# A change to a kernel

A Trainium2 kernel in raw Bass. Each change is traced through the code before it is run; then its result is given, and at the end why.

## The inputs

From the reference program:

~~~python
kernel_name = 'mk_decoder_preln_d2_seqx_r8_04e0b0'
~~~

The reference program's inputs, by name, type and shape:

~~~text
x: float32 [1, 1024, 128]
ctx_768: float32 [1, 6404, 96]
mask_BxS2_bf1: bool [1, 6404]
L0_attn_qkv_w: float32 [384, 128]
L0_attn_q_norm_w: float32 [128]
L0_attn_k_norm_w: float32 [128]
L0_attn_lr_proj_w: float32 [12, 128]
L0_attn_lr_proj_b: float32 [12]
L0_attn_w0: float32 [4, 64, 32]
L0_attn_w1: float32 [4, 32, 64]
L0_attn_w2: float32 [4, 64, 32]
L0_xattn_Wq: float32 [128, 128]
L0_xattn_bq: float32 [128]
L0_xattn_Wk: float32 [96, 128]
L0_xattn_bk: float32 [128]
L0_xattn_Wv: float32 [96, 128]
L0_xattn_bv: float32 [128]
L0_xattn_Wo: float32 [128, 128]
L0_xattn_bo: float32 [128]
L0_ffn_router_w: float32 [160, 128]
L0_ffn_expert_bias: float32 [160]
L0_ffn_w_gate: float32 [160, 64, 128]
L0_ffn_w_down: float32 [160, 128, 64]
L0_ffn_w_gate_shared: float32 [64, 128]
L0_ffn_w_down_shared: float32 [128, 64]
L1_attn_in_proj_w: float32 [128, 512]
L1_attn_conv_w: float32 [256, 4]
L1_attn_conv_b: float32 [256]
L1_attn_x_proj_w: float32 [256, 40]
L1_attn_dt_proj_w: float32 [8, 256]
L1_attn_dt_proj_b: float32 [256]
L1_attn_A_log: float32 [256, 16]
L1_attn_D: float32 [256]
L1_attn_out_proj_w: float32 [256, 128]
L1_attn_ln_g: float32 [128]
L1_attn_ln_b: float32 [128]
L1_xattn_g_norm: float32 [128]
L1_xattn_Wq: float32 [128, 512]
L1_xattn_Wkv: float32 [96, 1024]
L1_xattn_null_kv: float32 [2, 64]
L1_xattn_q_scale: float32 [64]
L1_xattn_k_scale: float32 [64]
L1_xattn_Wo: float32 [512, 128]
L1_xattn_g_out: float32 [128]
L1_ffn_router_gate: float32 [8, 128]
L1_ffn_w_gate: float32 [8, 512, 128]
L1_ffn_router_up: float32 [8, 128]
L1_ffn_w_up: float32 [8, 512, 128]
L1_ffn_router_down: float32 [8, 512]
L1_ffn_w_down: float32 [8, 128, 512]
~~~

## The kernel

This version passes the check below. Parts that the changes do not touch are left out, as marked.

~~~python
import numpy as np
import concourse.bass as bass
from concourse import mybir
from contextlib import ExitStack
P = 128
TOKENS = 1024
TILES = TOKENS // P
D = 128
HALF = TOKENS // 2
F32 = mybir.dt.float32
BF16 = mybir.dt.bfloat16
FP16 = mybir.dt.float16
# ... lines 13 to 19 left out
        self.engine, self.semaphore, self.count, self.turn = engine, semaphore, 0, 0
# ... lines 21 to 31 left out
        ins = nc.vector.bn_stats(stats[:, t, :], x[:, t, :])
    step(ins)
    for t in range(TILES):
        ins = nc.vector.bn_aggr(moments[:, t, :], stats[:, t, :])
# ... lines 36 to 39 left out
        ins = nc.vector.tensor_scalar(out[:, t, :], x[:, t, :], moments[:, t, 0:1], rstd[:, t:t + 1],
                                      ALU.subtract, ALU.mult)
# ... lines 42 to 68 left out
def load_far_queries(engine, k, d, u, loaded):
    hg, cols = u // 2, slice(HALF * (u % 2), HALF * (u % 2) + HALF)
    rows = d.q0_dram[64 * hg:64 * hg + 64, :, cols]
    for b, part in enumerate(QM_PARTS):
# ... lines 73 to 75 left out
def load_near_queries(engine, k, d, u, loaded):
    hg, cols = u // 2, slice(HALF * (u % 2), HALF * (u % 2) + HALF)
    rows = d.q0_dram[64 * hg:64 * hg + 64, :, cols]
    for r, part in QS_ROWS:
# ... lines 80 to 103 left out
def opening_stage(nc, k, d):
    with ExitStack() as ctx:
        sb = lambda name, shape, dt=F32: ctx.enter_context(nc.sbuf_tensor("a_" + name, shape, dt))
        ps = lambda name, shape: ctx.enter_context(nc.psum_tensor("a_" + name, shape, F32))
        sem = lambda name: k.semaphore("a_" + name)
# ... lines 109 to 166 left out
        inverted, masked = sem("inverted"), sem("masked")
        summed, rooted, kn_done, lo_done, k0_split, split = [
            sem(n) for n in ("summed", "rooted", "kn_done", "lo_done", "k0_split", "split")]
# ... lines 170 to 188 left out
        INVERT_AT = {at: slice(1664 * b, 1664 * b + 1664) for b, at in enumerate((0, 6, 19, 32))}
        REST = slice(INVERT_AT[0].stop, KVP)
# ... lines 191 to 196 left out
        with nc.Block() as block:
            @block.sync
            def _(sp):
# ... lines 200 to 225 left out
                near, first_keys = slice(0, 4), slice(0, FIRST_KEYS)
# ... lines 227 to 270 left out
            def _(e):
# ... lines 272 to 278 left out
                def context():
                    for tick in range(TICKS):
# ... lines 281 to 283 left out
                        if 0 <= t < KVT:
                            part = lambda i: k0_parts[t // 2 % 2][:, i, P * (t % 2):P * (t % 2) + P]
                            e.wait_ge(k0_done, t + 1)
                            finish(G.tensor_tensor(kr[:], kf[:], part(0), ALU.subtract), split)
                            finish(G.tensor_tensor(part(1), kr[:], zeros[:, 0:P], ALU.add), split)
                            finish(G.tensor_tensor(kf[:], kr[:], part(1), ALU.subtract), split)
# ... lines 290 to 335 left out
            def _(e):
                ACTIVATE = nc.scalar.activation
                def invert(tick):
                    row = real[CTX:CTX + 1, INVERT_AT[tick]]
                    ACTIVATE(row, row, ACT.Copy, scale=-1.0, bias=1.0).then_inc(inverted, 1)
# ... lines 341 to 462 left out
                for j in range(2):
                    e.wait_ge(s_q, j + 1)
                    cols = slice(512 * j, 512 * j + 512)
# ... lines 466 to 473 left out
            def _(e):
# ... lines 475 to 541 left out
                def query_forward(c, p):
# ... lines 543 to 546 left out
                    for w, cols in ((0, slice(0, 256)), (2, slice(256, 512))):
# ... lines 548 to 646 left out
            def _(e):
                step = Steps(e, dve)
                V = nc.vector
                def context():
                    def mask_chunk(n):
                        if n == 6:
                            e.wait_ge(spread_rest, 16)
                        if n in (0, 6, 13, 19):
                            e.wait_ge(inverted, (0, 6, 13, 19).index(n) + 1)
# ... lines 656 to 662 left out
                    for tick in range(TICKS):
                        yield
                        t = tick - 3
                        if 0 <= t < KVT:
                            s, cols = t // 2 % 2, slice(P * (t % 2), P * (t % 2) + P)
# ... lines 668 to 758 left out
                def query_products(c, p):
                    cols = slice(256 * p, 256 * p + 256)
# ... lines 761 to 864 left out
                for j in range(2):
                    cols = slice(HALF * j, HALF * j + HALF)
# ... lines 867 to 875 left out
    bank = [i % 3 if i < n - 1 or i % 3 else 1 for i in range(n)]
# ... lines 877 to 879 left out
KEY_BLOCKS = [slice(4 * 496 * b, min(4 * 496 * (b + 1), KVP)) for b in range(4)]
EXPERTS, INTER0, TOP0, SCALE0 = 160, 64, 8, 2.5
def xattn0_stage(nc, k, d):
    with ExitStack() as ctx:
        sb = lambda name, shape, dt=F32: ctx.enter_context(nc.sbuf_tensor("x_" + name, shape, dt))
        ps = lambda name, shape: ctx.enter_context(nc.psum_tensor("x_" + name, shape, F32))
        sem = lambda name: k.semaphore("x_" + name)
# ... lines 887 to 889 left out
        wo = sb("wo", [P, 2, P])
# ... lines 891 to 902 left out
        o_sb, on = sb("o_sb", [P, 512]), sb("on", [P, 512])
        sums, recip = sb("sums", [P, 512]), sb("recip", [P, 512])
# ... lines 905 to 916 left out
        psO = ps("O", [P, 512])
# ... lines 918 to 920 left out
        FAR_BLOCKS = [slice(KVP // 4 * b, KVP // 4 * (b + 1)) for b in range(4)]
# ... lines 922 to 933 left out
        o_copied, s_mm, s_copied, inverted, on_done, y_mm, y_done = [
            sem(n) for n in ("o_copied", "s_mm", "s_copied", "inverted", "on_done", "y_mm", "y_done")]
        f_load, to_pow, from_pow, f_xn, f_tr, f_xT = [
            sem(n) for n in ("f_load", "to_pow", "from_pow", "f_xn", "f_tr", "f_xT")]
        f_logits, f_biased, f_shares, f_comb, c_tr, c_copied, r_copied, c_stored = [
            sem(n) for n in ("f_logits", "f_biased", "f_shares", "f_comb", "c_tr", "c_copied", "r_copied", "c_stored")]
# ... lines 940 to 943 left out
        UNITS = 4
# ... lines 945 to 973 left out
        with nc.Block() as block:
            @block.sync
            def _(sp):
# ... lines 977 to 980 left out
                near, far = slice(0, 4), slice(4, 8)
# ... lines 982 to 988 left out
                for dst, src in ((wo[:], d.x0_wo), (sum_rows[:], d.sum_rows)):
# ... lines 990 to 997 left out
                for u in range(UNITS):
# ... lines 999 to 1007 left out
                    for t in range(0, TILES0, 2):
# ... lines 1009 to 1011 left out
                            sp.wait_ge(pv, TILES0 * (before // LOADS_IN_UNIT)
                                       + min(2 * (before % LOADS_IN_UNIT) + 2, TILES0))
                        i = 2 * (g % 2)
                        sp.dma_start(values[:, i:i + n, :], d.v0_dram[:, t:t + n, P * hg:P * hg + P])\
                            .then_inc(v_loaded[g % 2], 16)
                        if 2 <= g < 2 + 4 * (len(K_ROWS) + 1):
                            load_far_piece(g - 2)
                        if u == UNITS - 1 and t == STORE_AT:
                            sp.wait_ge(c_copied, 1)
                            sp.dma_start(d.comb_dram[0:P, 0:HALF], combT[:, 0, :]).then_inc(c_stored, 16)
                            sp.wait_ge(r_copied, 1)
                            sp.dma_start(d.comb_dram[P:EXPERTS, 0:HALF], combT[0:EXPERTS - P, 1, :])\
                                .then_inc(c_stored, 16)
                sp.wait_ge(c_stored, 32)
            @block.gpsimd
            def _(e):
                nc.gpsimd.memset(maxima[:], LOWEST).then_inc(consts, 1)
                e.wait_ge(consts, 1)
                for u in range(UNITS):
# ... lines 1031 to 1040 stand in the diff
                    e.wait_ge(m_tr, u + 1)
                    if u:
                        e.wait_ge(m_placed, 48 * u)
                    nc.scalar.activation(mrow[:], psM[2 * entry % 3][0:48, 0:P], ACT.Copy).then_inc(m_row, 1)
                def copy_output(u):
                    e.wait_ge(pv, TILES0 * (u + 1))
                    if u:
                        e.wait_ge(on_done, u)
                    nc.scalar.activation(o_sb[:], psO[:], ACT.Copy).then_inc(o_copied, 1)
                def copy_sums(u, entry):
                    e.wait_ge(s_mm, u + 1)
                    if u:
                        e.wait_ge(inverted, 4 * u)
                    nc.scalar.activation(sums[:], psM[2 * entry % 3][:], ACT.Copy).then_inc(s_copied, 1)
                for n in range(3 * EARLY):
                    e.wait_ge(pre_mm, 2 * n + 2)
                    if n >= 4:
                        e.wait_ge(pre_merged, n - 3)
# ... lines 1059 to 1075 left out
                def routing():
# ... lines 1077 to 1083 left out
                    nc.scalar.activation(combT[:, 0, :], psM[0][:], ACT.Copy).then_inc(c_copied, 1)
# ... lines 1085 to 1102 left out
            def _(e):
                T = nc.tensor
                e.wait_ge(k.q_first, 16 * (len(QM_PARTS) + len(QS_ROWS)))
                def maximum(u, pair, banks, done):
                    c, h, qt = pair_place(pair)
                    for j in range(2):
                        r = slice(64 * j, 64 * j + 64)
# ... lines 1110 to 1127 left out
                def weigh(u, t):
                    n, g = TILES0 * u + t, LOADS_IN_UNIT * u + t // 2
                    e.wait_ge(exped, 2 * n + 2)
                    if t % 2 == 0:
                        e.wait_ge(v_loaded[g % 2], 16 * (g // 2 + 1))
                    if u and t == 0:
                        e.wait_ge(o_copied, u)
                    i = 2 * (g % 2) + t % 2
                    for j in range(4):
                        ins = T.matmul(psO[32 * j:32 * j + 32, :], values[:, i, 32 * j:32 * j + 32],
                                       probs[:, n % 2, j, :], start=(t == 0), stop=(t == TILES0 - 1),
                                       skip_group_check=True)
                    ins.then_inc(pv, 1)
                def place_maxima(u, entry):
                    e.wait_ge(m_ready, u + 1)
                    T.transpose(free_banks(entry)[0][0:48, 0:P], mpf[:].rearrange("p a b -> p (a b)"), ident[:])\
                        .then_inc(m_tr, 1)
                def sum_up(u, entry):
                    e.wait_ge(o_copied, u + 1)
                    T.matmul(free_banks(entry)[0][:], sum_rows[:], o_sb[:], start=True, stop=True).then_inc(s_mm, 1)
                def project(u, entry):
# ... lines 1149 to 1154 stand in the diff
                def use_banks(u, kind, entry, pair_unit, pair):
                    if kind == "max":
                        next_maximum(pair_unit, pair, entry)
                    elif kind == "place":
                        place_maxima(u + 1, entry)
                    elif kind == "sums":
                        sum_up(u - 1, entry)
                    else:
                        project(u - 1, entry)
                def routing():
                    e.wait_ge(f_xn, 1)
                    e.wait_ge(y_done, UNITS - 1)
                    for t in range(4):
                        ins = T.transpose(psM[0][:, P * t:P * t + P], xn[:, t, :], ident[:])
                    ins.then_inc(f_tr, 1)
                    yield
                    e.wait_ge(f_load, 32)
                    e.wait_ge(f_xT, 1)
# ... lines 1173 to 1224 left out
                e.wait_ge(c_copied, 1)
# ... lines 1226 to 1229 left out
            def _(e):
# ... lines 1231 to 1295 left out
                def add_output(u, entry):
                    e.wait_ge(y_mm, u + 1)
                    xs = x[:, 4 * (u % 2):4 * (u % 2) + 4, :].rearrange("p t f -> p (t f)")
                    if u >= 2:
                        e.wait_ge(y_done, u - 1)
                    V.tensor_tensor(xs, xs, psM[2 * entry % 3][:], ALU.add).then_inc(y_done, 1)
                def invert(u, part):
                    e.wait_ge(s_copied, u + 1)
                    if u:
                        e.wait_ge(on_done, u)
                    cols = slice(P * part, P * part + P)
                    V.reciprocal(recip[:, cols], sums[:, cols]).then_inc(inverted, 1)
# ... lines 1308 to 1316 left out
                for u in range(UNITS):
                    for t in range(TILES0):
                        for kind, entry, pair_unit, pair in in_tile.get((u, t), ()):
# ... lines 1320 to 1325 left out
                            else:
                                add_output(u - 1, entry)
                                pass_on(y_done, u, entry)
# ... lines 1329 to 1371 left out
                e.wait_ge(y_done, UNITS)
# ... lines 1373 to 1375 left out
def moe0_stage(nc, k, d):
    with ExitStack() as ctx:
        sb = lambda name, shape, dt=F32: ctx.enter_context(nc.sbuf_tensor("f_" + name, shape, dt))
        sem = lambda name: k.semaphore("f_" + name)
# ... lines 1380 to 1403 left out
        s_comb, c_tr, c_copied, r_copied, c_stored = [sem(n) for n in ("comb", "c_tr", "c_copied", "r_copied", "c_stored")]
# ... lines 1405 to 1410 left out
        out_copied, out_tr, added = sem("out_copied"), sem("out_tr"), sem("added")
# ... lines 1412 to 1419 left out
        def turns(engine, body, second_front, first_tail):
            for c in range(OPEN_TURNS):
                body(0, c, c * ITEMS, False, second_front)
            with engine.Fori(OPEN_TURNS, TURNS - 1) as c:
# ... lines 1424 to 1427 left out
            with engine.Fori(CLOSE_TURNS, TURNS - 1) as c:
                body(1, c, c * ITEMS + PAIRS, False, None)
            body(1, TURNS - 1, PAIRS + (TURNS - 1) * ITEMS, True, None)
        with nc.Block() as block:
            @block.sync
            def _(sp):
# ... lines 1434 to 1441 left out
                def store_rows(h):
                    cols = slice(HALF * h, HALF * h + HALF)
                    sp.wait_ge(c_copied, 1)
# ... lines 1445 to 1461 left out
                with sp.Fori(0, OPEN_TURNS) as c:
                    load_turn(c * ITEMS, c * PAIRS_IN_TURN + PAIRS_IN_TURN, 0)
                store_rows(1)
                with sp.Fori(OPEN_TURNS, TURNS - 1) as c:
# ... lines 1466 to 1468 left out
                with sp.Fori(0, TURNS - 1) as c:
                    load_turn(c * ITEMS + PAIRS, c * PAIRS_IN_TURN + PAIRS_IN_TURN, 1)
            @block.gpsimd
            def _(e):
                mine = slice(4, 8)
# ... lines 1474 to 1476 left out
            def _(e):
# ... lines 1478 to 1483 left out
                def front():
                    h, cols = 1, slice(HALF, TOKENS)
# ... lines 1486 to 1494 left out
                    A(combT[:, 0, cols], banks[0][:], ACT.Copy).then_inc(c_copied, 1)
# ... lines 1496 to 1500 left out
                def body(h, c, n, last, pieces):
# ... lines 1502 to 1512 left out
            def _(e):
# ... lines 1514 to 1544 left out
                def tail(h):
                    e.wait_ge(out_copied, h + 1)
                    e.wait_ge(c_copied, 1)
                    for t in range(4):
                        cols = slice(HALF * h + P * t, HALF * h + P * t + P)
# ... lines 1550 to 1558 left out
                def down(h, i, n, pair, last):
                    e.wait_ge(hidden_done, n + (1 + HID0))
                    T.matmul(out_ps[h][:], weights[:, pair, P:2 * P],
                             hidden[:, i % ITEM_SLOTS, :], start=False, stop=last, skip_group_check=True).then_inc(down_mm, 1)
# ... lines 1563 to 1567 left out
                def body(h, c, n, last, pieces):
                    pair = c * PAIRS_IN_TURN
                    for i in range(ITEMS):
                        if i + 2 < ITEMS:
                            gate(h, i + 2, n + (i + 2), pair + (i + 2), c * 16 + 16)
                        elif not last:
# ... lines 1574 to 1576 left out
                        down(h, i, n + i, pair + i, last and i == ITEMS - 1)
# ... lines 1578 to 1585 left out
            def _(e):
# ... lines 1587 to 1590 left out
                def front():
                    h = 1
                    mine, tiles = slice(4 * h, 4 * h + 4), range(4 * h, 4 * h + 4)
# ... lines 1594 to 1648 left out
                def tail(h):
                    e.wait_ge(out_tr, h + 1)
                    xs = x[:, 4 * h:4 * h + 4, :].rearrange("p t f -> p (t f)")
                    V.tensor_tensor(xs, xs, banks[h][:], ALU.add).then_inc(added, 1)
                    yield
                def body(h, c, n, last, pieces):
# ... lines 1655 to 1666 left out
                e.wait_ge(added, 2)
DIN, STATES, DT_RANK, TAPS = 256, 16, 8, 4
CH = DIN // P
PROJ = DT_RANK + 2 * STATES
def mamba_stage(nc, k, d):
    with ExitStack() as ctx:
        sb = lambda name, shape, dt=F32: ctx.enter_context(nc.sbuf_tensor("ssm_" + name, shape, dt))
        sem = lambda name: k.semaphore("ssm_" + name)
# ... lines 1675 to 1680 left out
        a_log, skip = sb("a_log", [P, CH, STATES]), sb("skip", [P, CH])
        ln_g, ln_b = sb("ln_g", [P, 1]), sb("ln_b", [P, 1])
        sel = sb("sel", [3 * PROJ, 2 * STATES * P], BF16)
        stats, moments = sb("stats", [P, TILES, 6]), sb("moments", [P, TILES, 2])
        var, rstd, mhalf = sb("var", [P, TILES]), sb("rstd", [P, 2, TILES]), k.mhalf
        ratio, scale = sb("ratio", [P, TILES]), sb("scale", [P, TILES])
        xl, xn, xnT = sb("xl", [P, TILES, D]), sb("xn", [P, TILES, D]), sb("xnT", [P, TOKENS])
        upad = sb("upad", [P, CH, TOKENS + TAPS - 1])
        conv = [sb(f"conv{i}", [P, CH, TOKENS]) for i in range(2)]
        u, zs = sb("u", [P, CH, TOKENS]), sb("zs", [P, CH, TOKENS])
        dbc = sb("dbc", [DT_RANK, TOKENS])
        neg_ident = sb("neg_ident", [PROJ, PROJ], BF16)
        dbc_parts = sb("dbc_parts", [PROJ, 3, TOKENS], BF16)
        stack = sb("stack", [3 * PROJ, TOKENS], BF16)
        z, en, eu, et = sb("z", [P, CH, TOKENS]), sb("en", [P, CH, TOKENS]), sb("eu", [P, CH, TOKENS]), sb("et", [P, CH, TOKENS])
        delta, du = sb("delta", [P, CH, TOKENS]), sb("du", [P, CH, TOKENS])
        a = sb("a", [P, CH, STATES])
        a_neg = sb("a_neg", [P, CH * STATES])
        drive = sb("drive", [P, CH, TOKENS])
        state, read = sb("state", [P, 2, CH, TOKENS]), sb("read", [P, 2, CH, TOKENS])
# ... lines 1701 to 1707 stand in the diff
        with nc.Block() as block:
            @block.sync
            def _(sp):
                column = lambda v: v.rearrange("(f o) -> f o", o=1)
                for dst, src in ((in_proj[:], d.m_in_proj), (ln_g[:], column(d.m_ln_g)), (ln_b[:], column(d.m_ln_b))):
                    sp.dma_start(dst, src).then_inc(S["load_in"], 16)
                for dst, src in ((conv_w[:], d.m_conv_w), (conv_b[:], d.m_conv_b), (a_log[:], d.m_a_log),
                                 (x_proj[:], d.m_x_proj), (dt_proj[:], d.m_dt_proj), (dt_b[:], d.m_dt_b),
                                 (skip[:], d.m_d), (out_proj[:], d.m_out_proj)):
                    sp.dma_start(dst, src).then_inc(S["load"], 16)
                sp.dma_start(sel[:], d.m_sel).then_inc(S["load_sel"], 16)
                for part in range(3):
                    sp.wait_ge(S["split"], part + 1)
                    sp.dma_start(stack[PROJ * part:PROJ * part + PROJ, :], dbc_parts[:, part, :]).then_inc(S["stacked"], 16)
                sp.wait_ge(S["stacked"], 48)
            @block.gpsimd
            def _(e):
                for n in range(2):
                    e.wait_ge(S["to_pow"], n + 1)
                    nc.gpsimd.tensor_tensor(rstd[:, n, :], (var, ratio)[n][:], mhalf[:], ALU.pow)\
# ... lines 1728 to 1741 stand in the diff
                e.wait_ge(S["load"], 16 * LOADS)
                A(a[:], a_log[:], ACT.Exp).then_inc(S["a_exp"], 1)
                for h in range(2):
                    e.wait_ge(S["tr"], h + 1)
                    cols = slice(512 * h, 512 * h + 512)
                    A(xnT[:, cols], B[0][:, cols], ACT.Copy).then_inc(S["xT"], 1)
                e.wait_ge(S["biased"], 1)
                for j in range(CH):
                    e.wait_ge(S["xz"], j + 1)
                    A(upad[:, j, TAPS - 1:], B[1 + j][:], ACT.Identity, bias=in_bias[:, j:j + 1]).then_inc(S["copied"], 1)
                for j in range(CH):
                    e.wait_ge(S["xz"], 3 + j)
                    A(zs[:, j, :], B[3 if j == 0 else 0][:], ACT.Silu, bias=in_bias[:, 2 + j:3 + j]).then_inc(S["copied"], 1)
                for j in range(CH):
                    e.wait_ge(S["conv_done"], j + 1)
                    A(u[:, j, :], conv[1][:, j, :], ACT.Silu).then_inc(S["silu_done"], 1)
                e.wait_ge(S["dbc_mm"], 1)
                A(dbc[:], B[0][0:DT_RANK, :], ACT.Copy).then_inc(S["dbc_done"], 1)
# ... lines 1760 to 1772 left out
                e.sem_inc(S["c_copied"], C0)
                with e.Fori(0, STATES // 2) as m:
                    for s in range(2):
                        for j in range(CH):
                            e.wait_ge(S["scanned"], 4 * m + (2 * s + j + SCAN0))
                            A(B[1][:], delta[:, j, :], ACT.Exp,
                              scale=a_neg[:, bass.ds(2 * m + (s + STATES * j), 1)]).then_inc(S["decayed"], 1)
                        e.wait_ge(S["c_mm"], 2 * m + (s + 1))
                        e.wait_ge(S["was_read"], 4 * m + (2 * s - 2 + READ0))
                        A(c_rows[:, s, :], B[0][:], ACT.Copy).then_inc(S["c_copied"], 1)
            @block.tensor
            def _(e):
# ... lines 1785 to 1813 left out
                        ins = T.matmul(B[1 + j][:, 512 * h:512 * h + 512], dt_proj[:, P * j:P * j + P],
                                       dbc[:, 512 * h:512 * h + 512], start=True, stop=True)
                    ins.then_inc(S["dt_mm"], 1)
                for part in range(2):
                    e.wait_ge(S["split"], part + 1)
                    for h in range(2):
                        ins = T.matmul(B[0][0:PROJ, 512 * h:512 * h + 512], neg_ident[:],
                                       dbc_parts[:, part, 512 * h:512 * h + 512], start=False, stop=(part == 1),
                                       skip_group_check=True)
                    ins.then_inc(S["reduced"], 1)
                e.wait_ge(S["stacked"], 48)
                e.wait_ge(S["load_sel"], 16)
                e.wait_ge(S["split"], 3)
                e.wait_ge(S["z_done"], CH)
                def spread(bank, row):
                    for h in range(2):
                        ins = T.matmul(B[bank][:, 512 * h:512 * h + 512], sel[:, bass.ds(row * P, P)],
                                       stack[:, 512 * h:512 * h + 512], start=True, stop=True)
# ... lines 1832 to 1838 stand in the diff
                                           skip_group_check=True)
                        ins.then_inc(S["y_all"] if last else S["y_mm"], 1)
                def spread_c(n):
                    e.wait_ge(S["driven"], 2 * n + (2 + DRIVEN0))
                    spread(0, n + STATES).then_inc(S["c_mm"], 1)
                def spread_b(n):
                    e.wait_ge(S["c_copied"], n + C0)
                    spread(0, n).then_inc(S["b_mm"], 1)
                def next_state(n, s, first=False):
                    spread_c(n + 1)
                    spread_b(n + 2)
                    add_reads(n, s, first)
                spread(0, 0).then_inc(S["b_mm"], 1)
                spread_c(0)
                spread_b(1)
                next_state(0, 0, first=True)
                next_state(1, 1)
                with e.Fori(1, STATES // 2 - 1) as m:
                    for s in range(2):
                        next_state(2 * m + s, s)
                spread_c(STATES - 1)
                add_reads(STATES - 2, 0)
                add_reads(STATES - 1, 1, last=True)
                for j in range(CH):
                    e.wait_ge(S["gated"], j + 1)
                    for t in range(TILES):
                        ins = T.matmul(B[0][:, P * t:P * t + P], conv[1][:, j, P * t:P * t + P], out_proj[:, j, :],
                                       start=(j == 0 and t % 4 == 0), stop=(j == CH - 1), skip_group_check=True)
                        if j == CH - 1 and t % 4 == 3:
                            ins.then_inc(S["out_mm"], 1)
            @block.vector
            def _(e):
                V = nc.vector
                step = Steps(e, S["dve"])
                for name, start in (("driven", DRIVEN0), ("was_read", READ0), ("y_mm", Y0), ("scanned", SCAN0)):
# ... lines 1874 to 1910 left out
                def split_rows(part):
                    if part:
                        e.wait_ge(S["reduced"], part)
                    V.tensor_copy(dbc_parts[:, part, :], B[0][0:PROJ, :]).then_inc(S["split"], 1)
# ... lines 1915 to 1925 left out
                for j in range(CH):
                    e.wait_ge(S["one"], j + 1)
                    V.scalar_tensor_tensor(et[:, j, :], eu[:, j, :], -1.0, en[:, j, :], ALU.add, ALU.subtract)\
                        .then_inc(S["a_done"], 1)
                for j in range(CH):
                    e.wait_ge(S["lned"], j + 1)
                    V.scalar_tensor_tensor(z[:, j, :], z[:, j, :], 0.0, delta[:, j, :], ALU.max, ALU.add)\
                        .then_inc(S["a_done"], 1)
                for j in range(CH):
                    e.wait_ge(S["inved"], j + 1)
                    e.wait_ge(S["a_done"], CH + j + 1)
                    step(V.tensor_tensor(et[:, j, :], et[:, j, :], du[:, j, :], ALU.mult))
                    V.tensor_tensor(delta[:, j, :], z[:, j, :], et[:, j, :], ALU.subtract).then_inc(S["soft"], 1)
                    e.wait_ge(S["soft"], j + 1)
                    ins = V.tensor_tensor(du[:, j, :], delta[:, j, :], u[:, j, :], ALU.mult)
                    step(ins)
                with e.Fori(0, STATES // 2) as m:
                    for s in range(2):
                        e.wait_ge(S["b_mm"], 2 * m + (s + 1))
                        for j in range(CH):
                            e.wait_ge(S["scanned"], 4 * m + (2 * s + j - 1 + SCAN0))
                            V.tensor_tensor(drive[:, j, :], du[:, j, :], B[0][:], ALU.mult).then_inc(S["driven"], 1)
                            e.wait_ge(S["driven"], 4 * m + (2 * s + j + 1 + DRIVEN0))
                            e.wait_ge(S["decayed"], 4 * m + (2 * s + j + 1))
# ... lines 1950 to 1955 stand in the diff
                                                ALU.mult, ALU.add))
                    V.tensor_tensor(conv[1][:, j, :], conv[0][:, j, :], zs[:, j, :], ALU.mult).then_inc(S["gated"], 1)
                for h in range(2):
                    e.wait_ge(S["out_mm"], h + 1)
                    xs = x[:, 4 * h:4 * h + 4, :].rearrange("p t f -> p (t f)")
                    V.tensor_tensor(xs, xs, B[0][:, 512 * h:512 * h + 512], ALU.add).then_inc(S["added"], 1)
                e.wait_ge(S["added"], 2)
HEADS1, DH1 = 8, 64
INNER1 = HEADS1 * DH1
SCALE1 = 8.0
MASKED = -1e4
M_PARTS = 2
MAX_BANKS1 = banks_in_turn(8)
def stable_norm(nc, step, x, out, top, stats, moments, var, rstd, to_pow, wait_pow):
    V = nc.vector
    step(V.tensor_reduce(top[:, 0, :], x[:], AX.X, ALU.max))
    step(V.reciprocal(top[:, 1, :], top[:, 0, :]))
    step(V.tensor_tensor(out[:], x[:], top[:, 1, :].unsqueeze(2).to_broadcast([P, TILES, D]), ALU.mult))
# ... lines 1974 to 1980 left out
def xattn1_stage(nc, k, d):
    with ExitStack() as ctx:
        sb = lambda name, shape, dt=F32: ctx.enter_context(nc.sbuf_tensor("y_" + name, shape, dt))
        ps = lambda name, shape: ctx.enter_context(nc.psum_tensor("y_" + name, shape, F32))
        sem = lambda name: k.semaphore("y_" + name)
# ... lines 1986 to 1996 left out
        wq, wo = sb("wq", [P, INNER1]), sb("wo", [P, 4, D])
# ... lines 1998 to 2014 left out
        o_sb, recip = xnT[:, 0:512], xnT[:, 512:1024]
# ... lines 2016 to 2018 left out
        psO = [psO_pair[:, i, :] for i in range(2)]
        psM = ps("M", [P, 2, 512])
        names = ("load consts dve to_pow from_pow xn tr xT wq_done q_mm squared summed rooted q_done q_tr hi_done "
                 "lo_done q_done_rest inverted_q q_first q_rest ones_in scored exped pv max_mm max_done spare_mm spare_copied merged "
                 "summed_v m_ready m_tr m_row m_placed "
                 "o_mm o_copied s_mm inverted on_done y_mm y_done").split()
        S = {n: sem(n) for n in names}
        k_loaded = [sem(f"k_loaded{s}") for s in range(2)]
        v_loaded = [sem(f"v_loaded{s}") for s in range(2)]
        LOADS = 9
        UNITS = 8
        LEAD = 3
        REAL_TILES, LAST_KEYS = 51, 272
        LAST = KEY_TURNS - 1
        FINISH_AT = (KEY_TURNS - 3, KEY_TURNS - 2, KEY_TURNS - 1)
        GIVE_AT = (KEY_TURNS - LEAD, KEY_TURNS - LEAD + 1)
        KEYS_AT = (80, 80 * 7, 80 + 80 * 7, 160 * 7)
        PV0, MAX0, SUM0, SPARE0, MERGED0 = 4, 2, 4, 2, 2
        def turns(engine, body, first, last):
            for c in range(first):
                body(c)
            with engine.Fori(first, KEY_TURNS - last) as c:
# ... lines 2041 to 2046 stand in the diff
            return 2 if isinstance(c, int) and c * TILES_IN_TURN + i == REAL_TILES - 1 else 1
        def left_out(c, i):
            return isinstance(c, int) and c * TILES_IN_TURN + i >= REAL_TILES
        def ahead(u, c):
            if isinstance(c, int) and c >= KEY_TURNS - LEAD:
                return u + 2, c + LEAD - KEY_TURNS
            return u + 1, c + LEAD
        def before(u, c):
            if isinstance(c, int) and c > KEY_TURNS - LEAD:
                return u + 2, c + LEAD - 1 - KEY_TURNS
            return u + 1, c + LEAD - 1
        def number(u, c, g):
            return c * 2 + (2 * KEY_TURNS * u + g)
        def merge_number(u, c, g):
            return c * 2 + (2 * (KEY_TURNS - 1) * u + g - 2)
        with nc.Block() as block:
            @block.sync
            def _(sp):
                column = lambda v: v.rearrange("(f o) -> f o", o=1)
                for dst, src in ((g_norm[:], column(d.x1_g)), (wq[:], d.x1_wq), (wo[:], d.x1_wo),
# ... lines 2067 to 2095 left out
                for u in range(UNITS):
# ... lines 2097 to 2106 left out
                    if u % 2 == 0 and pair + 1 < 4:
                        with sp.Fori(0, 6) as c:
# ... lines 2109 to 2113 left out
                        with sp.Fori(7, KEY_TURNS) as c:
                            load_values(c)
                    else:
                        with sp.Fori(0, KEY_TURNS) as c:
# ... lines 2118 to 2142 left out
            def _(e):
# ... lines 2144 to 2161 left out
                def put_maxima_in_rows(u):
# ... lines 2163 to 2165 left out
                    A(mrow[:], psO[u % 2][0:8 * M_PARTS, 0:P], ACT.Copy).then_inc(S["m_row"], 1)
# ... lines 2167 to 2182 left out
                with e.Fori(1, LAST) as c:
# ... lines 2184 to 2193 left out
                for u in range(UNITS):
# ... lines 2195 to 2212 left out
                    def copy_output(u):
                        e.wait_ge(S["o_mm"], u + 1)
                        if u:
                            e.wait_ge(S["y_mm"], u)
                        A(o_sb, psO[u % 2], ACT.Copy).then_inc(S["o_copied"], 1)
# ... lines 2218 to 2220 left out
            def _(e):
# ... lines 2222 to 2248 left out
                def maximum(u, c, qt, out, done):
                    q0 = P * qt
                    for j in range(2):
                        r = slice(DH1 * j, DH1 * j + DH1)
# ... lines 2253 to 2273 left out
                def scores(u, tile, slot, n):
# ... lines 2275 to 2278 left out
                    for j in range(2):
                        keys = slice(tile * P + KVP * j, tile * P + KVP * j + P)
# ... lines 2281 to 2284 left out
                def weigh(u, c, n, i):
# ... lines 2286 to 2288 left out
                    for j in range(2):
                        ins = T.matmul(psO[u % 2][DH1 * j:DH1 * j + DH1, :], values[:, i, DH1 * j:DH1 * j + DH1],
# ... lines 2291 to 2293 left out
                def place_maxima(u):
                    e.wait_ge(S["m_ready"], u + 1)
                    if u >= 2:
                        e.wait_ge(S["y_done"], u - 1)
                    T.transpose(psO[u % 2][0:8 * M_PARTS, 0:P], mpf[:].rearrange("p a b -> p (a b)"), ident[:])\
                        .then_inc(S["m_tr"], 1)
                def zeros(u, start):
                    for j in range(2):
                        ins = T.matmul(psO[u % 2][DH1 * j:DH1 * j + DH1, :], zero[:, 0:DH1], zero[:], start=start,
                                       stop=not start, skip_group_check=True)
                    return ins
                def sum_rows(u):
                    e.wait_ge(S["o_copied"], u + 1)
                    e.wait_ge(S["summed_v"], KVT * (u + 1) + SUM0)
                    for j in range(2):
                        ins = T.matmul(psO[u % 2][DH1 * j:DH1 * j + DH1, :], ones[:],
                                       acc[:, u % 2, 512 * j:512 * j + 512], start=True, stop=True,
                                       skip_group_check=True)
# ... lines 2312 to 2319 stand in the diff
                for c in range(KEY_TURNS):
                    for g in range(2):
                        earliest(c, g)
                        early_spare(0, c, g)
                e.wait_ge(S["q_rest"], 16 * 20)
                first(1, 0, 0)
                for g in range(2):
                    early_spare(1, 0, g)
                place_maxima(0)
                first(1, 0, 1)
                for c in range(1, LEAD):
                    for g in range(2):
                        first(1, c, g)
                        early_spare(1, c, g)
                e.wait_ge(S["ones_in"], 16)
                e.wait_ge(S["consts"], 3)
                e.wait_ge(S["m_placed"], 16 * M_PARTS)
                e.wait_ge(S["spare_copied"], number(1, LEAD - 1, 1) + 1 + SPARE0)
# ... lines 2338 to 2371 left out
            def _(e):
# ... lines 2373 to 2447 left out
                        step(V.tensor_reduce(spare, running[:, u % 2, :, :, 0:128], AX.X, ALU.max))
                    else:
                        e.wait_ge(S["max_done"], number(u, KEY_TURNS, 0) + MAX0)
                        step(V.tensor_reduce(mneg[:], mine.rearrange("p j q n -> p (j q) n"), AX.X, ALU.max, negate=True))
                        step(V.tensor_copy(mpart[:, 0, :], mneg[:]))
                        step(V.tensor_tensor(mres[:], mneg[:], mpart[:, 0, :], ALU.subtract))
                        step(V.tensor_copy(mpart[:, 1, :], mres[:]))
                        if u:
                            e.wait_ge(S["m_tr"], u)
                        V.tensor_copy(mpf[:], mpart[:]).then_inc(S["m_ready"], 1)
                def invert(u, part):
                    e.wait_ge(S["s_mm"], u + 1)
                    cols = slice(P * part, P * part + P)
                    V.reciprocal(recip[:, cols], psO[u % 2][:, cols]).then_inc(S["inverted"], 1)
                def normalise(u):
                    e.wait_ge(S["inverted"], 4 * (u + 1))
                    V.tensor_tensor(o_sb, o_sb, recip, ALU.mult).then_inc(S["on_done"], 1)
                def add_output(u):
# ... lines 2466 to 2475 stand in the diff
                    e.wait_ge(S["summed_v"], n + SUM0)
                    if isinstance(c, int) and c == 0 and i == 0:
                        if u >= 2:
                            e.wait_ge(S["s_mm"], u - 1)
                        ins = V.tensor_copy(acc[:, u % 2, :], probs[:, i, :])
                    else:
                        ins = V.tensor_tensor(acc[:, u % 2, :], acc[:, u % 2, :], probs[:, i, :], ALU.add)
                    ins.then_inc(S["summed_v"], ends(c, i))
                def finish(half, part):
                    mine = slice(4 * half, 4 * half + 4)
                    mean, variance = moments[:, mine, 0], moments[:, mine, 1]
                    if part == 0:
                        for t in range(4 * half, 4 * half + 4):
                            ins = V.bn_stats(stats[:, t, :], ysum[:, t, :])
                        step(ins)
                        for t in range(4 * half, 4 * half + 4):
                            ins = V.bn_aggr(moments[:, t, :], stats[:, t, :])
                        step(ins)
# ... lines 2494 to 2513 left out
                with e.Fori(1, LAST) as c:
# ... lines 2515 to 2526 left out
                for u in range(UNITS):
                    def body(c):
                        at = c if isinstance(c, int) else None
                        for i in range(TILES_IN_TURN):
                            if not left_out(c, i):
                                add(u, c, i)
                            if i == 0 and not (u == 0 and at == 0):
                                merge(*before(u, c), 1)
                            if at in GIVE_AT and i % 2 and u + 1 < UNITS:
                                give_maxima(u + 1, 2 * (at - GIVE_AT[0]) + i // 2)
                            if i == 2:
                                merge(*ahead(u, c), 0)
                            if i % 2 == 0:
                                take(*ahead(u, c), i // 2)
                            if u and at == 0 and i >= 2:
                                invert(u - 1, i - 2)
                            if u and at == 1 and i in (1, 3):
                                invert(u - 1, 2 + i // 2)
                            if u and at == 2 and i == 2:
                                normalise(u - 1)
                            if u and at == 3 and i == 2:
                                add_output(u - 1)
                            if u == UNITS - 1 and at in FINISH_AT and i == 1:
                                e.wait_ge(S["y_done"], UNITS - 1)
# ... lines 2551 to 2558 stand in the diff
                    finish(1, part)
E1, I1 = 8, 512
IC = I1 // P
def moe1_stage(nc, k, d):
    with ExitStack() as ctx:
        sb = lambda name, shape, dt=F32: ctx.enter_context(nc.sbuf_tensor("g_" + name, shape, dt))
        sem = lambda name: k.semaphore("g_" + name)
        B = [ctx.enter_context(nc.psum_tensor(f"g_b{i}", [P, 512], F32)) for i in range(8)]
        x, ident = k.x, k.ident
        w_in = sb("w_in", [P, E1, 2, I1])
        w_down = sb("w_down", [P, IC, E1 * D])
        routers, router_down = sb("routers", [P, 2 * E1]), sb("router_down", [P, IC, E1])
        iota = sb("iota", [P, E1])
        stats, moments = sb("stats", [P, TILES, 6]), sb("moments", [P, TILES, 2])
        var, rstd, mhalf = sb("var", [P, TILES]), sb("rstd", [P, TILES]), k.mhalf
        xn, xnT = sb("xn", [P, TILES, D]), sb("xnT", [P, TOKENS])
        logits = sb("logits", [P, 2 * TILES, E1])
        comb = sb("comb", [P, TILES * 2 * E1])
# ... lines 2577 to 2587 left out
        names = ("load w_in_loaded w_down_loaded dve to_pow from_pow xn tr xT_all logits_mm logits_sb diffed exped in_mm "
                 "mixed silu_done inter_done i_tr iT rd_mm down_mm ddiff dexp y_done").split()
        S = {n: sem(n) for n in names}
# ... lines 2591 to 2608 left out
        with nc.Block() as block:
# ... lines 2610 to 2640 left out
            def _(e):
# ... lines 2642 to 2654 left out
                def products(t, items):
                    if t == TILES:
                        return
                    for n in items:
                        if (t, n) == (0, 2):
                            e.wait_ge(S["logits_sb"], 1)
                        need(e, S["mixed"], ITEMS * t + n - 3)
                        T.matmul(B[n % 4][:], xnT[:, P * t:P * t + P], w_in[:, n // 2, n % 2, :], start=True, stop=True)\
                            .then_inc(S["in_mm"], 1)
# ... lines 2664 to 2675 left out
                def down(t, g):
                    e.wait_ge(S["iT"], t + 1)
                    need(e, S["y_done"], 2 * t + g - 1)
# ... lines 2679 to 2682 left out
                products(0, range(ITEMS))
                e.wait_ge(S["w_down_loaded"], 16)
                for t in range(TILES):
                    products(t + 1, range(0, 5))
                    turn(t)
                    products(t + 1, range(5, 8))
                    route(t)
                    down(t, 0)
                    products(t + 1, range(8, 12))
                    down(t, 1)
                    products(t + 1, range(12, ITEMS))
            @block.vector
            def _(e):
# ... lines 2696 to 2741 left out
                def combine(t, g):
                    e.wait_ge(S["down_mm"], 2 * t + g + 1)
                    for ex in range(4 * g, 4 * g + 4):
# ... lines 2745 to 2750 left out
                        else:
                            ins.then_inc(S["y_done"], 1)
                            e.wait_ge(S["y_done"], 2 * t + g + 1)
# ... lines 2754 to 2769 left out
def runs(numbers):
    first = [n for n in numbers if n - 1 not in numbers]
    last = [n for n in numbers if n + 1 not in numbers]
    return [range(a, b + 1) for a, b in zip(first, last)]
# ... lines 2774 to 2814 left out
def layout(w):
# ... lines 2816 to 2847 left out
    wo = np.zeros((2, 4, 32, P), f32)
    wo[:, :, :16] = w["L0_xattn_Wo"].reshape(2, 4, 16, P)
    a["x0_wo"] = wo.reshape(2, P, P).transpose(1, 0, 2)
# ... lines 2851 to 2864 left out
    sel = np.zeros((3, PROJ, 2 * STATES, P), f32)
    for n in range(2 * STATES):
        sel[:, DT_RANK + n, n] = 1
    a["m_sel"] = sel.reshape(3 * PROJ, 2 * STATES * P).astype(bf16)
# ... lines 2869 to 2895 left out
~~~

## The check

Each version is built for the chip and then run in the instruction-level simulator with its race detector on. The run must end, and the outputs must be finite and agree with the reference within bounds. A version can fail by a data race, a semaphore race, a deadlock, NaN or inf, wrong values, a read of memory that it has not written, or a refusal by the build. The simulator fills memory that was never written with NaN and refuses most reads of bytes that still belong to an earlier tile.

## Change 1, to the kernel above

~~~diff
--- before.py
+++ after.py
@@ -1031,10 +1031,17 @@
                     if u == UNITS - 1:
                         e.wait_ge(to_pow, 1)
                         nc.gpsimd.tensor_tensor(rstd[:], var[:], k.mhalf[:, 0:4], ALU.pow).then_inc(from_pow, 1)
-                    e.wait_ge(inverted, 4 * (u + 1))
                     if u:
                         e.wait_ge(y_mm, u)
-                    nc.gpsimd.tensor_tensor(on[:], o_sb[:], recip[:], ALU.mult).then_inc(on_done, 1)
+                    if u < UNITS - 1:
+                        e.wait_ge(inverted, 4 * (u + 1))
+                        nc.gpsimd.tensor_tensor(on[:], o_sb[:], recip[:], ALU.mult).then_inc(on_done, 1)
+                    else:
+                        for part in range(4):
+                            cols = slice(P * part, P * part + P)
+                            e.wait_ge(inverted, 4 * u + part + 1)
+                            nc.gpsimd.tensor_tensor(on[:, cols], o_sb[:, cols], recip[:, cols], ALU.mult)\
+                                .then_inc(on_done, 1)
             @block.scalar
             def _(e):
                 def put_maxima_in_rows(u, entry):
@@ -1149,6 +1156,8 @@
                     e.wait_ge(on_done, u + 1)
                     bank = free_banks(entry)[0]
                     for t in range(4):
+                        if u == UNITS - 1:
+                            e.wait_ge(on_done, u + t + 1)
                         ins = T.matmul(bank[:, P * t:P * t + P], on[:, P * t:P * t + P], wo[:, u // 2, :],
                                        start=True, stop=True)
                     ins.then_inc(y_mm, 1)
@@ -1701,7 +1710,7 @@
         c_rows = sb("c_rows", [P, 2, TOKENS])
         names = ("load load_in load_sel consts dve to_pow from_pow scaled_in bias_mm biased xn tr xT xz copied conv_done "
                  "silu_done dbc_mm dbc_done reduced split stacked dt_mm z_done neg exped one lned inved soft driver a_exp "
-                 "a_done b_mm c_mm c_copied decayed driven scanned was_read y_mm y_all gated out_mm added").split()
+                 "a_done b_mm c_mm c_copied decayed driven scanned was_read last_read y_mm y_all gated out_mm added").split()
         S = {n: sem(n) for n in names}
         LOADS_IN, LOADS = 3, 8
         DRIVEN0, READ0, Y0, SCAN0, C0 = 2, 4, 4, 2, 1
@@ -1728,14 +1737,18 @@
                         .then_inc(S["from_pow"], 1)
                 e.wait_ge(S["from_pow"], 2)
                 nc.gpsimd.memset(upad[:, :, 0:TAPS - 1], 0.0).then_inc(S["consts"], 1)
-                with e.Fori(0, STATES // 2) as m:
+                def products(m, s, channels):
+                    e.wait_ge(S["c_copied"], 2 * m + (s + 1 + C0))
+                    for j in channels:
+                        e.wait_ge(S["scanned"], 4 * m + (2 * s + j + 1 + SCAN0))
+                        e.wait_ge(S["y_mm"], 4 * m + (2 * s + j - 3 + Y0))
+                        nc.gpsimd.tensor_tensor(read[:, s, j, :], state[:, s, j, :], c_rows[:, s, :], ALU.mult)\
+                            .then_inc(S["was_read"], 1)
+                with e.Fori(0, STATES // 2 - 1) as m:
                     for s in range(2):
-                        e.wait_ge(S["c_copied"], 2 * m + (s + 1 + C0))
-                        for j in range(CH):
-                            e.wait_ge(S["scanned"], 4 * m + (2 * s + j + 1 + SCAN0))
-                            e.wait_ge(S["y_mm"], 4 * m + (2 * s + j - 3 + Y0))
-                            nc.gpsimd.tensor_tensor(read[:, s, j, :], state[:, s, j, :], c_rows[:, s, :], ALU.mult)\
-                                .then_inc(S["was_read"], 1)
+                        products(m, s, range(CH))
+                products(STATES // 2 - 1, 0, range(CH))
+                products(STATES // 2 - 1, 1, range(1))
             @block.scalar
             def _(e):
                 A = nc.scalar.activation
@@ -1832,7 +1845,10 @@
                     return ins
                 def add_reads(n, s, first=False, last=False):
                     for j in range(CH):
-                        e.wait_ge(S["was_read"], 2 * n + (j + 1 + READ0))
+                        if last and j == 1:
+                            e.wait_ge(S["last_read"], 1)
+                        else:
+                            e.wait_ge(S["was_read"], 2 * n + (j + 1 + READ0))
                         for h in range(2):
                             ins = T.matmul(B[2 + j][:, 512 * h:512 * h + 512], ident[:],
                                            read[:, s, j, 512 * h:512 * h + 512], start=first, stop=last,
@@ -1950,6 +1966,10 @@
                             e.wait_ge(S["was_read"], 4 * m + (2 * s + j - 3 + READ0))
                             V.tensor_tensor_scan(state[:, s, j, :], B[1][:], drive[:, j, :], 0.0, ALU.mult,
                                                  ALU.add).then_inc(S["scanned"], 1)
+                e.wait_ge(S["c_copied"], STATES + C0)
+                e.wait_ge(S["y_mm"], 2 * STATES - 4 + Y0)
+                e.wait_ge(S["scanned"], 2 * STATES + SCAN0)
+                V.tensor_tensor(read[:, 1, 1, :], state[:, 1, 1, :], c_rows[:, 1, :], ALU.mult).then_inc(S["last_read"], 1)
                 for j in range(CH):
                     e.wait_ge(S["y_all"], j + 1)
                     step(V.scalar_tensor_tensor(conv[0][:, j, :], u[:, j, :], skip[:, j:j + 1], B[2 + j][:],
@@ -2041,6 +2061,8 @@
                 body(c)
             for c in range(KEY_TURNS - last, KEY_TURNS):
                 body(c)
+        def projected(u):
+            return psO[(u + (u == UNITS - 1)) % 2]
         def width(c):
             return LAST_KEYS if isinstance(c, int) and c == LAST else 512
         def ends(c, i):
@@ -2312,8 +2334,12 @@
                     ins.then_inc(S["s_mm"], 1)
                 def project(u):
                     e.wait_ge(S["on_done"], u + 1)
+                    if u == UNITS - 1:
+                        e.wait_ge(S["y_done"], u)
                     for t in range(4):
-                        ins = T.matmul(psO[u % 2][:, P * t:P * t + P], o_sb[:, P * t:P * t + P], wo[:, u // 2, :],
+                        if u == UNITS - 1:
+                            e.wait_ge(S["on_done"], u + t + 1)
+                        ins = T.matmul(projected(u)[:, P * t:P * t + P], o_sb[:, P * t:P * t + P], wo[:, u // 2, :],
                                        start=True, stop=True)
                     ins.then_inc(S["y_mm"], 1)
                 e.wait_ge(k_loaded[0], KEYS_AT[0])
@@ -2466,10 +2492,10 @@
                     e.wait_ge(S["y_mm"], u + 1)
                     ys = ysum[:, 4 * (u % 2):4 * (u % 2) + 4, :].rearrange("p t f -> p (t f)")
                     if u < 2:
-                        V.tensor_copy(ys, psO[u % 2]).then_inc(S["y_done"], 1)
+                        V.tensor_copy(ys, projected(u)).then_inc(S["y_done"], 1)
                     else:
                         e.wait_ge(S["y_done"], u - 1)
-                        V.tensor_tensor(ys, ys, psO[u % 2], ALU.add).then_inc(S["y_done"], 1)
+                        V.tensor_tensor(ys, ys, projected(u), ALU.add).then_inc(S["y_done"], 1)
                 def add(u, c, i):
                     n = c * TILES_IN_TURN + (KVT * u + i)
                     e.wait_ge(S["exped"], n + 1)
@@ -2551,8 +2577,10 @@
                                 finish(0, FINISH_AT.index(at))
                     turns(e, body, 4, LEAD + 1)
                 for part in range(4):
+                    cols = slice(P * part, P * part + P)
                     invert(UNITS - 1, part)
-                normalise(UNITS - 1)
+                    e.wait_ge(S["inverted"], 4 * (UNITS - 1) + part + 1)
+                    V.tensor_tensor(o_sb[:, cols], o_sb[:, cols], recip[:, cols], ALU.mult).then_inc(S["on_done"], 1)
                 add_output(UNITS - 1)
                 e.wait_ge(S["y_done"], UNITS)
                 for part in range(3):
~~~

### Trace

**1. Inventory.**
- `xattn0_stage`, gpsimd: for u = 3 the product into `on` becomes four 128-column pieces, each incrementing `on_done`. The `y_mm` wait moves ahead of the `inverted` wait.
- `project` (xattn0): for u = 3, an extra `on_done` wait before each matmul.
- mamba names: new semaphore `last_read`.
- mamba gpsimd: the loop becomes `products`. Fori covers m = 0..6, then m = 7, s = 0 with both channels, then s = 1 with channel 0 only.
- `add_reads`: the last j = 1 waits on `last_read`.
- mamba vector: after the scans, one product writes `read[:, 1, 1, :]`.
- `xattn1_stage`: `projected(u)` selects psO[0] for u = 7. `project` gains `y_done` and per-piece `on_done` waits, `add_output` reads `projected(u)`, and the closing `normalise` becomes four pieces.

**2. xattn0 counts.** Units 0 to 2 each increment `on_done` once, giving 3. Unit 3 brings 4, 5, 6 and 7. `project` waits `u + 1` = 4, then `u + t + 1` = 4, 5, 6, 7 for t = 0..3. Piece t of `on` is `P * t` to `P * t + P`, exactly the stationary slice of matmul t. Could a later piece's increment meet an earlier wait? The Trainium skill states that each Q7 core takes its instructions FIFO and that completion needs all eight cores, so piece t+1 cannot complete before piece t. The counts match the data.

**3. Other waiters on xattn0's `on_done`.** `copy_output(u)` and `invert(u, part)` wait for u, at most 3, and value 3 is reached only when unit 2's whole product is done. None of these printed waits is met early by the extra increments.

**4. xattn0 inputs of each piece.** Piece `part` waits `inverted` ≥ 13, 14, 15, 16. `V.reciprocal(recip[:, cols], sums[:, cols]).then_inc(inverted, 1)` counts one per part, 12 after three units. The calls for unit 3 are in lines left out, so their order of parts is not visible; the printed signature takes parts 0 to 3. `o_sb` is ordered by `o_copied` → `s_mm` → `s_copied` → `inverted`. The vector engine may still write column piece t+1 of `recip` while gpsimd reads piece t: disjoint bytes.

Does an early start of `project` touch a bank in use? `copy_sums` has read the sums bank before `s_copied` reaches 4, and every `invert` waits for that; `invert` itself reads `sums` in SBUF. No PSUM reader is exposed by starting after piece 0.

The moved wait `y_mm` ≥ 3 comes from `project(2)`, which needs `on_done` 3, already given by unit 2. No cycle. It also still protects `on` from project(2)'s reads, before all four pieces.

**5. mamba, gpsimd counts.** `was_read` starts at READ0 = 4. Fori with m = 0..6 gives 28 increments, to 32. m = 7, s = 0 gives 34, and s = 1, j = 0 gives 35. The final value was 36 before.

Waiters: scalar at m = 7, s = 1 asks 28 + 0 + 4 = 32. Vector at m = 7, s = 1, j = 1 asks 28 + 2 + 1 − 3 + 4 = 32. `add_reads(14)` asks 33 and 34. `add_reads(15, last)` with j = 0 asks 30 + 1 + 4 = 35. Its j = 1 would have asked 36, but takes the branch on `last_read` ≥ 1. No printed waiter asks for the missing value.

First trip, m = 0, s = 0, j = 0: `c_copied` ≥ 2, `scanned` ≥ 3, `y_mm` ≥ 1, as before. With m = 7 as a Python integer, `4 * m + (...)` is an ordinary integer.

**6. mamba, the moved product.** Original conditions at m = 7, s = 1, j = 1: `c_copied` ≥ 14 + 2 + 1 = 17, `scanned` ≥ 28 + 2 + 1 + 1 + 2 = 34, `y_mm` ≥ 28 + 2 + 1 − 3 + 4 = 32. The new vector waits are `STATES + C0` = 17, `2 * STATES + SCAN0` = 34 and `2 * STATES - 4 + Y0` = 32. All equal.

Value 32 of `y_mm` is 28 tensor increments: `add_reads` 0 to 13, so the previous use of `read[:, 1, 1, :]` (n = 13) is finished. The gpsimd write of that slot for n = 13 precedes it through `was_read`. The read of `state[:, 1, 1, :]` follows the scan on the same engine, and the DRAIN warning asks for a semaphore there; the `scanned` wait is that semaphore. `c_rows[:, 1, :]` is ACT's copy of state 15 and is not rewritten afterwards.

**7. mamba, deadlock question.** Vector now blocks on `y_mm` 32 and `c_copied` 17 before `y_all`. `add_reads(13)` lies in the Fori at m = 6, after `spread_c(14)` and `spread_b(15)`. Those need `driven` 2·14 + 4 = 32 and `c_copied` 16, which do not depend on the new vector instruction. `spread_c(15)` needs `driven` 34, reached after both last drive products. ACT's last copy needs `was_read` 32 and `c_mm` 16. Then `last_read` releases j = 1, whose increment gives `y_all` 2. The chain ends.

Operands: both SBUF inputs of the `tensor_tensor` start at partition 0, so the different-quadrant hang does not arise. Sharing the port with gpsimd costs only time.

**8. xattn1 banks.** `psO_pair[:, i, :]` is 512 fp32 each, taken from `psM`-style shapes of 2 KiB, one bank per i. `projected(6)` is psO[0]; `projected(7)` is psO[(7 + 1) % 2] = psO[0]. `sum_rows(7)` writes psO[1], and `invert(7, part)` reads psO[1]. Is there a collision while tensor projects piece 0 and vector inverts piece 1? The writes go to psO[0], the reads to psO[1]: different banks.

Is psO[0] still being read by `add_output(6)`? `e.wait_ge(S["y_done"], u)` with u = 7 needs seven outputs added; `add_output(6)` runs at u = 7, turn 3, giving exactly 7. Vector reaches that long before its tail, so no cycle arises. psO[0]'s other printed users index by `u % 2` with even u; a call with u = 8 would lie in lines left out.

**9. xattn1 counts and RAW.** `on_done` is 7 after `normalise(6)`, then 8, 9, 10, 11. `project(7)` waits 8, then 7 + t + 1 = 8, 9, 10, 11. `inverted` stands at 28 (four parts per unit), and each piece waits 28 + part + 1, which its own `invert` just gave; that is the semaphore for `recip`. The in-place piece of `o_sb` is read by tensor only after its own increment, while vector writes the next columns. `s_mm` 8 implies `o_copied` 8, since `sum_rows(7)` waited for it.

Is `o_sb[:, cols]` legal? `o_sb` and `recip` are views of `xnT`, and `project` and `invert` already slice them this way. `projected` is defined after `psO` and `UNITS`.

**10. xattn1 output.** `add_output(7)` waits `y_mm` 8, set by the fourth matmul; matmuls complete in order, so psO[0] is whole. `start=True` on each matmul clears bits, not data, and no accumulation follows, so earlier column pieces stay intact. The result goes into `ysum[:, 4:8]`, and `y_done` reaches 8 for the closing wait.

**11. Weighing.** No fault was found in the printed lines. The riskiest new access is tensor's write of psO[0] in `project(7)`, closed by `e.wait_ge(S["y_done"], u)`; next is vector's write of `read[:, 1, 1, :]`, closed by the wait `2 * STATES - 4 + Y0`. What remains open is hidden tail code that might wait on `on_done` or reuse psO[0]. The forecast is that the version passes.

Verdict before the run: it passes the check (chance of passing: 90 in 100).

### Result

The version passed the check.

## Why change 1 passed

A near version failed with a data race:

~~~text
PsumBankConflict: PSUM bank conflict (core 0): PE WRITE(y_O) and the earlier DVE READ(y_O) both use PSUM bank 5, partitions 0-31, and nothing orders them: the earlier instruction is DVE instruction #2609 and engine PE is only synchronized with DVE instructions through #2608.
Prior Instruction I-23528 : DVE Reciprocal wait:S[y_s_mm]>=8 out=[dt.float32@y_xnT_set+640:[[1024, 128], [1, 128]]] in=[dt.float32@y_O_set+640:[[1024, 128], [1, 128]]]  update:S[y_inverted]++1
[cut]
~~~

From that version to this one:

~~~diff
--- before.py
+++ after.py
@@ -2062,4 +2062,6 @@
             for c in range(KEY_TURNS - last, KEY_TURNS):
                 body(c)
+        def projected(u):
+            return psO[(u + (u == UNITS - 1)) % 2]
         def width(c):
             return LAST_KEYS if isinstance(c, int) and c == LAST else 512
@@ -2333,8 +2335,10 @@
                 def project(u):
                     e.wait_ge(S["on_done"], u + 1)
+                    if u == UNITS - 1:
+                        e.wait_ge(S["y_done"], u)
                     for t in range(4):
                         if u == UNITS - 1:
                             e.wait_ge(S["on_done"], u + t + 1)
-                        ins = T.matmul(psO[u % 2][:, P * t:P * t + P], o_sb[:, P * t:P * t + P], wo[:, u // 2, :],
+                        ins = T.matmul(projected(u)[:, P * t:P * t + P], o_sb[:, P * t:P * t + P], wo[:, u // 2, :],
                                        start=True, stop=True)
                     ins.then_inc(S["y_mm"], 1)
@@ -2489,8 +2493,8 @@
                     ys = ysum[:, 4 * (u % 2):4 * (u % 2) + 4, :].rearrange("p t f -> p (t f)")
                     if u < 2:
-                        V.tensor_copy(ys, psO[u % 2]).then_inc(S["y_done"], 1)
+                        V.tensor_copy(ys, projected(u)).then_inc(S["y_done"], 1)
                     else:
                         e.wait_ge(S["y_done"], u - 1)
-                        V.tensor_tensor(ys, ys, psO[u % 2], ALU.add).then_inc(S["y_done"], 1)
+                        V.tensor_tensor(ys, ys, projected(u), ALU.add).then_inc(S["y_done"], 1)
                 def add(u, c, i):
                     n = c * TILES_IN_TURN + (KVT * u + i)
~~~

The easiest place to break is the tail of `xattn1_stage`. After the change, PE starts `project(7)` as soon as piece 0 of `o_sb` is normalised, while DVE still has `invert(UNITS - 1, part)` to run for parts 1 to 3. Those calls read the sums from `psO[u % 2]`, which is `psO[1]` for u = 7.

The near version projected into the same `psO[1]`. Its message names a PE write of y_O and the DVE Reciprocal #2609, with PE synchronised only through #2608. The Reciprocal's input offset 640 is 512 + 128, so it is part 1 of the second bank; #2608 is likely the multiply of piece 0. Disjoint columns did not help: the message objects to an unordered pair in one bank and the same partitions. The Trainium skill's PSUM page states the same rule by bank and quadrant.

Here `return psO[(u + (u == UNITS - 1)) % 2]` sends unit 7's output to `psO[0]`, and `add_output` reads it there through the same function. The earlier reader of `psO[0]`, `add_output(6)`, is closed off by `e.wait_ge(S["y_done"], u)` with u = 7. The old tail kept one bank safely because `normalise` waited for all four parts and incremented `on_done` only then.

On a chip. No chip run of this version is shown, and a pass in the simulator leaves that open.

The trace in hindsight. The forecast was right. Step 8 decided it: it asked whether piece 0's projection meets part 1's reciprocal, and found writes in `psO[0]` and reads in `psO[1]`. That is the pair in the near version's message.

Recounted: `was_read` ends at 35 and the last waiter on it asks 35; the moved mamba product waits for 17, 32 and 34; `on_done` in `xattn1_stage` runs 8 to 11.

Step 8 took the shape of `psO_pair` from lines left out; the message's partition step of 1024 with offset 640 agrees with two runs of 512. The pass settles, for the simulator only, the hidden order of xattn0's `invert` calls and a possible hidden reuse of `psO[0]` or wait on `on_done`.

To carry over. When a whole-tile step is cut into pieces so that matmuls start earlier, check whether the matmul's PSUM bank is still being read for the later pieces. If the output moves to another bank, check the wait for that bank's last reader and that the consumer moves too.
